# Expert stage: paced issue of the first list's row scatter from the GpSimd queue, using filler memsets

A Trainium2 kernel in raw Bass, reviewed for correctness before it was run.

## The reference

~~~python
import numpy as np
import jax
import jax.numpy as jnp
def _softmax(x, axis=-1):
    return jax.nn.softmax(x, axis=axis)
def _gelu(x):
    return jax.nn.gelu(x, approximate=True)
def _silu(x):
    return jax.nn.silu(x)
def _sigmoid(x):
    return jax.nn.sigmoid(x)
def _layernorm(x, axis=-1, eps=1e-05):
    m = jnp.mean(x, axis=axis, keepdims=True)
    v = jnp.var(x, axis=axis, keepdims=True)
    return (x - m) / jnp.sqrt(v + eps)
def _scatter_add(tgt, idx, src, axis=0):
    return tgt.at[idx].add(src)
def _segment_sum(src, seg, n):
    return jax.ops.segment_sum(src, seg, n)
kernel_name = 'mk_hybrid_d1_jaxref_r8_733ad4'
def setup_inputs(seed: int=0):
    np.random.seed(seed)
    _w = jnp.asarray
    def _L0_attn_a_setup():
        import jax, jax.numpy as jnp
        import numpy as np
        B, S, D = (2, 1024, 128)
        NH = 4
        DH = D // NH
        DHID = 2 * DH
        CHUNK = 256
        BASE_LR_INV = float(np.log(np.expm1(0.001)))
        NS_COEFFS = ((4.0848, -6.8946, 2.927), (3.9505, -6.3029, 2.6377), (3.7418, -5.5913, 2.3037), (2.8769, -3.1427, 1.2046), (2.8366, -3.0525, 1.2012))
        def rms_norm(x, w, eps=1e-06):
            return x * jax.lax.rsqrt(jnp.mean(x * x, axis=-1, keepdims=True) + eps) * w
        def l2_normalize(x):
            return x / (jnp.linalg.norm(x, axis=-1, keepdims=True) + 1e-05)
        def silu(x):
            return x * jax.nn.sigmoid(x)
        def newton_schulz5(G):
            trans = G.shape[1] > G.shape[2]
            X = jnp.swapaxes(G, 1, 2) if trans else G
            X = X / (jnp.linalg.norm(X, axis=(1, 2), keepdims=True) + 1e-07)
            for a, b, c in NS_COEFFS:
                A = X @ jnp.swapaxes(X, 1, 2)
                Bm = b * A + c * (A @ A)
                X = a * X + Bm @ X
            return jnp.swapaxes(X, 1, 2) if trans else X
        ks = jax.random.split(jax.random.key(seed), 8)
        f32 = jnp.float32
        return {'hidden_states': jax.random.normal(ks[0], (B, S, D), f32), 'qkv_w': jax.random.normal(ks[1], (3 * D, D), f32) / np.sqrt(D), 'q_norm_w': jnp.ones((D,), f32), 'k_norm_w': jnp.ones((D,), f32), 'lr_proj_w': jax.random.normal(ks[2], (3 * NH, D), f32) / np.sqrt(D), 'lr_proj_b': jnp.zeros((3 * NH,), f32), 'w0': jax.random.normal(ks[3], (NH, DHID, DH), f32) / np.sqrt(DH), 'w1': jax.random.normal(ks[4], (NH, DH, DHID), f32) / np.sqrt(DHID), 'w2': jax.random.normal(ks[5], (NH, DHID, DH), f32) / np.sqrt(DH)}
    _L0_attn_a_in = _L0_attn_a_setup()
    def _L0_attn_b_setup():
        import jax, jax.numpy as jnp
        import numpy as np
        N_HEADS = 16
        def _rope_cos_sin(hs, T, dtype):
            t = jnp.arange(1, T + 1, dtype=dtype)[:, None]
            i = jnp.arange(hs // 2, dtype=dtype)
            theta = (1.0 / 10000.0) ** (2.0 * i / hs)
            ang = t * theta
            return (jnp.cos(ang), jnp.sin(ang))
        def _apply_rope(u, cos, sin):
            ue = u[..., ::2]
            uo = u[..., 1::2]
            real = cos * ue - sin * uo
            out = jnp.stack([real, jnp.zeros_like(real)], axis=-1)
            return out.reshape(u.shape)
        key = jax.random.key(seed)
        ks = jax.random.split(key, 6)
        B, T, H = (2, 256, 128)
        scale = 0.02
        return {'x': jax.random.normal(ks[0], (B, T, H), dtype=jnp.float32), 'Wq': jax.random.normal(ks[1], (H, H), dtype=jnp.float32) * scale, 'bq': jnp.zeros((H,), dtype=jnp.float32), 'Wk': jax.random.normal(ks[2], (H, H), dtype=jnp.float32) * scale, 'bk': jnp.zeros((H,), dtype=jnp.float32), 'Wv': jax.random.normal(ks[3], (H, H), dtype=jnp.float32) * scale, 'bv': jnp.zeros((H,), dtype=jnp.float32), 'Wo': jax.random.normal(ks[4], (H, H), dtype=jnp.float32) * scale, 'bo': jnp.zeros((H,), dtype=jnp.float32)}
    _L0_attn_b_in = _L0_attn_b_setup()
    def _L0_ffn_setup():
        import jax, jax.numpy as jnp
        import numpy as np
        NUM_EXPERTS = 8
        TOP_K = 2
        CAPACITY_FACTOR = 1.25
        key = jax.random.key(seed)
        ks = jax.random.split(key, 5)
        B, S, D, H, E = (4, 256, 128, 256, NUM_EXPERTS)
        scale = 0.02
        return {'x': jax.random.normal(ks[0], (B, S, D), dtype=jnp.float32), 'gate_w': jax.random.normal(ks[1], (E, D), dtype=jnp.float32) * scale, 'gate_proj_w': jax.random.normal(ks[2], (E, H, D), dtype=jnp.float32) * scale, 'up_proj_w': jax.random.normal(ks[3], (E, H, D), dtype=jnp.float32) * scale, 'down_proj_w': jax.random.normal(ks[4], (E, D, H), dtype=jnp.float32) * scale}
    _L0_ffn_in = _L0_ffn_setup()
    _d = {'L0_attn_a_hidden_states': _L0_attn_a_in['hidden_states'], 'L0_attn_a_qkv_w': _L0_attn_a_in['qkv_w'], 'L0_attn_a_q_norm_w': _L0_attn_a_in['q_norm_w'], 'L0_attn_a_k_norm_w': _L0_attn_a_in['k_norm_w'], 'L0_attn_a_lr_proj_w': _L0_attn_a_in['lr_proj_w'], 'L0_attn_a_lr_proj_b': _L0_attn_a_in['lr_proj_b'], 'L0_attn_a_w0': _L0_attn_a_in['w0'], 'L0_attn_a_w1': _L0_attn_a_in['w1'], 'L0_attn_a_w2': _L0_attn_a_in['w2'], 'L0_attn_b_Wq': _L0_attn_b_in['Wq'], 'L0_attn_b_bq': _L0_attn_b_in['bq'], 'L0_attn_b_Wk': _L0_attn_b_in['Wk'], 'L0_attn_b_bk': _L0_attn_b_in['bk'], 'L0_attn_b_Wv': _L0_attn_b_in['Wv'], 'L0_attn_b_bv': _L0_attn_b_in['bv'], 'L0_attn_b_Wo': _L0_attn_b_in['Wo'], 'L0_attn_b_bo': _L0_attn_b_in['bo'], 'L0_ffn_gate_w': _L0_ffn_in['gate_w'], 'L0_ffn_gate_proj_w': _L0_ffn_in['gate_proj_w'], 'L0_ffn_up_proj_w': _L0_ffn_in['up_proj_w'], 'L0_ffn_down_proj_w': _L0_ffn_in['down_proj_w']}
    _x0 = _d['L0_attn_a_hidden_states']
    _d['L0_attn_a_hidden_states'] = jax.random.normal(jax.random.fold_in(jax.random.key(seed), 1), (4, 1024, 128), dtype=_x0.dtype)
    del _x0
    return _d
def reference(L0_attn_a_hidden_states, L0_attn_a_qkv_w, L0_attn_a_q_norm_w, L0_attn_a_k_norm_w, L0_attn_a_lr_proj_w, L0_attn_a_lr_proj_b, L0_attn_a_w0, L0_attn_a_w1, L0_attn_a_w2, L0_attn_b_Wq, L0_attn_b_bq, L0_attn_b_Wk, L0_attn_b_bk, L0_attn_b_Wv, L0_attn_b_bv, L0_attn_b_Wo, L0_attn_b_bo, L0_ffn_gate_w, L0_ffn_gate_proj_w, L0_ffn_up_proj_w, L0_ffn_down_proj_w):
    def _L0_attn_a_ref(hidden_states, qkv_w, q_norm_w, k_norm_w, lr_proj_w, lr_proj_b, w0, w1, w2):
        import jax, jax.numpy as jnp
        import numpy as np
        B, S, D = (2, 1024, 128)
        NH = 4
        DH = D // NH
        DHID = 2 * DH
        CHUNK = 256
        BASE_LR_INV = float(np.log(np.expm1(0.001)))
        NS_COEFFS = ((4.0848, -6.8946, 2.927), (3.9505, -6.3029, 2.6377), (3.7418, -5.5913, 2.3037), (2.8769, -3.1427, 1.2046), (2.8366, -3.0525, 1.2012))
        def rms_norm(x, w, eps=1e-06):
            return x * jax.lax.rsqrt(jnp.mean(x * x, axis=-1, keepdims=True) + eps) * w
        def l2_normalize(x):
            return x / (jnp.linalg.norm(x, axis=-1, keepdims=True) + 1e-05)
        def silu(x):
            return x * jax.nn.sigmoid(x)
        def newton_schulz5(G):
            trans = G.shape[1] > G.shape[2]
            X = jnp.swapaxes(G, 1, 2) if trans else G
            X = X / (jnp.linalg.norm(X, axis=(1, 2), keepdims=True) + 1e-07)
            for a, b, c in NS_COEFFS:
                A = X @ jnp.swapaxes(X, 1, 2)
                Bm = b * A + c * (A @ A)
                X = a * X + Bm @ X
            return jnp.swapaxes(X, 1, 2) if trans else X
        b, s, d = hidden_states.shape
        qkv = hidden_states @ qkv_w.T
        q, k, v = jnp.split(qkv, 3, axis=-1)
        q = rms_norm(q, q_norm_w)
        k = rms_norm(k, k_norm_w)
        def to_heads(x):
            return x.reshape(b, s, NH, DH).transpose(0, 2, 1, 3).reshape(b * NH, s, DH)
        q = l2_normalize(to_heads(q))
        k = l2_normalize(to_heads(k))
        v = to_heads(v)
        lr = jax.nn.softplus(hidden_states @ lr_proj_w.T + lr_proj_b + BASE_LR_INV)
        lr = lr.reshape(b, s, NH, 3).transpose(0, 2, 1, 3).reshape(b * NH, s, 3)
        W0 = jnp.tile(w0, (b, 1, 1))
        W1 = jnp.tile(w1, (b, 1, 1))
        W2 = jnp.tile(w2, (b, 1, 1))
        n0 = jnp.linalg.norm(W0, axis=2, keepdims=True)
        n1 = jnp.linalg.norm(W1, axis=2, keepdims=True)
        n2 = jnp.linalg.norm(W2, axis=2, keepdims=True)
        nc = s // CHUNK
        def chunked(x):
            return x.reshape(b * NH, nc, CHUNK, -1).transpose(1, 0, 2, 3)
        qc, kc, vc, lrc = (chunked(q), chunked(k), chunked(v), chunked(lr))
        def renorm(w, n):
            return w / (jnp.linalg.norm(w, axis=2, keepdims=True) + 1e-05) * n
        def step(carry, xs):
            W0, W1, W2 = carry
            qi, ki, vi, li = xs
            l0, l1, l2 = (li[..., 0], li[..., 1], li[..., 2])
            gq = silu(jnp.einsum('bhd,bcd->bhc', W0, qi))
            hq = jnp.einsum('bhd,bcd->bhc', W2, qi)
            o = jnp.einsum('boh,bhc->bco', W1, gq * hq)
            gba = jnp.einsum('bhd,bcd->bhc', W0, ki)
            hbm = jnp.einsum('bhd,bcd->bhc', W2, ki)
            sg = silu(gba)
            hidden = sg * hbm
            dhid = jnp.einsum('boh,bco->bhc', W1, vi)
            dhbm = dhid * sg
            dgate = dhid * hbm
            sig = jax.nn.sigmoid(gba)
            dgba = dgate * sig * (1 + gba * (1 - sig))
            dw1 = jnp.einsum('bco,bhc,bc->boh', vi, hidden, l1)
            dw0 = jnp.einsum('bhc,bcd,bc->bhd', dgba, ki, l0)
            dw2 = jnp.einsum('bhc,bcd,bc->bhd', dhbm, ki, l2)
            dw0, dw1, dw2 = (newton_schulz5(dw0), newton_schulz5(dw1), newton_schulz5(dw2))
            W0 = renorm(W0 + dw0, n0)
            W1 = renorm(W1 + dw1, n1)
            W2 = renorm(W2 + dw2, n2)
            return ((W0, W1, W2), o)
        _, os_ = jax.lax.scan(step, (W0, W1, W2), (qc, kc, vc, lrc))
        out = os_.transpose(1, 0, 2, 3).reshape(b * NH, s, DH)
        return out.reshape(b, NH, s, DH).transpose(0, 2, 1, 3).reshape(b, s, d)
    def _L0_attn_b_ref(x, Wq, bq, Wk, bk, Wv, bv, Wo, bo):
        import jax, jax.numpy as jnp
        import numpy as np
        N_HEADS = 16
        def _rope_cos_sin(hs, T, dtype):
            t = jnp.arange(1, T + 1, dtype=dtype)[:, None]
            i = jnp.arange(hs // 2, dtype=dtype)
            theta = (1.0 / 10000.0) ** (2.0 * i / hs)
            ang = t * theta
            return (jnp.cos(ang), jnp.sin(ang))
        def _apply_rope(u, cos, sin):
            ue = u[..., ::2]
            uo = u[..., 1::2]
            real = cos * ue - sin * uo
            out = jnp.stack([real, jnp.zeros_like(real)], axis=-1)
            return out.reshape(u.shape)
        B, T, H = x.shape
        nh = N_HEADS
        hs = H // nh
        def proj(W, b):
            y = jnp.einsum('bth,oh->bto', x, W) + b
            return y.reshape(B, T, nh, hs).transpose(0, 2, 1, 3)
        Q = proj(Wq, bq)
        K = proj(Wk, bk)
        V = proj(Wv, bv)
        cos, sin = _rope_cos_sin(hs, T, x.dtype)
        Q = _apply_rope(Q, cos, sin)
        K = _apply_rope(K, cos, sin)
        scores = jnp.einsum('bhqd,bhkd->bhqk', Q, K) * (1.0 / jnp.sqrt(jnp.asarray(hs, x.dtype)))
        causal = jnp.tril(jnp.ones((T, T), dtype=bool))
        scores = jnp.where(causal, scores, jnp.asarray(-10000000000.0, x.dtype))
        att = jax.nn.softmax(scores, axis=-1)
        y = jnp.einsum('bhqk,bhkd->bhqd', att, V)
        y = y.transpose(0, 2, 1, 3).reshape(B, T, H)
        return jnp.einsum('bth,oh->bto', y, Wo) + bo
    def _L0_ffn_ref(x, gate_w, gate_proj_w, up_proj_w, down_proj_w):
        import jax, jax.numpy as jnp
        import numpy as np
        NUM_EXPERTS = 8
        TOP_K = 2
        CAPACITY_FACTOR = 1.25
        B, S, D = x.shape
        E, K = (NUM_EXPERTS, TOP_K)
        T = B * S
        xf = x.reshape(T, D)
        logits = xf @ gate_w.T
        probs = jax.nn.softmax(logits, axis=-1)
        top_p, top_i = jax.lax.top_k(probs, K)
        w = top_p / (jnp.sum(top_p, axis=-1, keepdims=True) + 1e-09)
        capacity = int(CAPACITY_FACTOR * T / E)
        oh = jax.nn.one_hot(top_i, E, dtype=jnp.int32)
        rank = jnp.cumsum(oh, axis=0) - 1
        my_rank = jnp.sum(rank * oh, axis=-1)
        keep = (my_rank < capacity).astype(w.dtype)
        comb = jnp.einsum('tk,tke->te', w * keep, oh.astype(w.dtype))
        out = jnp.zeros_like(xf)
        for e in range(E):
            g = jax.nn.silu(xf @ gate_proj_w[e].T)
            u = xf @ up_proj_w[e].T
            y = g * u @ down_proj_w[e].T
            out = out + comb[:, e:e + 1] * y
        return out.reshape(B, S, D)
    x = L0_attn_a_hidden_states
    x = x + _L0_attn_a_ref(_layernorm(x, axis=-1), L0_attn_a_qkv_w, L0_attn_a_q_norm_w, L0_attn_a_k_norm_w, L0_attn_a_lr_proj_w, L0_attn_a_lr_proj_b, L0_attn_a_w0, L0_attn_a_w1, L0_attn_a_w2)
    x = x + _L0_ffn_ref(_layernorm(x, axis=-1), L0_ffn_gate_w, L0_ffn_gate_proj_w, L0_ffn_up_proj_w, L0_ffn_down_proj_w)
    x = x + _L0_attn_b_ref(_layernorm(x, axis=-1), L0_attn_b_Wq, L0_attn_b_bq, L0_attn_b_Wk, L0_attn_b_bk, L0_attn_b_Wv, L0_attn_b_bv, L0_attn_b_Wo, L0_attn_b_bo)
    x = x + _L0_ffn_ref(_layernorm(x, axis=-1), L0_ffn_gate_w, L0_ffn_gate_proj_w, L0_ffn_up_proj_w, L0_ffn_down_proj_w)
    return x
_drawn_inputs = setup_inputs
def setup_inputs(seed=0):
    import zlib
    import numpy as np
    out = dict(_drawn_inputs(seed))
    spreads = {'L0_attn_a_q_norm_w': (1.0, 0.6),
     'L0_attn_a_k_norm_w': (1.0, 0.6),
     'L0_attn_a_lr_proj_b': (0.0, 0.8),
     'L0_attn_b_bq': (0.0, 0.8),
     'L0_attn_b_bk': (0.0, 0.8),
     'L0_attn_b_bv': (0.0, 0.319),
     'L0_attn_b_bo': (0.0, 0.1)}
    factors = {'L0_attn_a_qkv_w': 3.211,
     'L0_attn_a_lr_proj_w': 4.31,
     'L0_attn_a_w0': 3.553,
     'L0_attn_a_w1': 3.625,
     'L0_attn_a_w2': 3.532,
     'L0_attn_b_Wq': 8.0,
     'L0_attn_b_Wk': 8.0,
     'L0_attn_b_Wv': 8.0,
     'L0_ffn_gate_w': 5.689,
     'L0_ffn_gate_proj_w': 4.97,
     'L0_ffn_up_proj_w': 4.962,
     'L0_ffn_down_proj_w': 4.965}
    for name, (base, spread) in spreads.items():
        noise = np.random.default_rng([zlib.crc32(name.encode()), seed]).standard_normal(out[name].shape)
        drawn = base * np.exp(spread * noise) if base else spread * noise
        out[name] = jnp.asarray(drawn.astype(out[name].dtype))
    for name, factor in factors.items():
        out[name] = (out[name] * factor).astype(out[name].dtype)
    return out
~~~

## The kernel before

This version passed the check below.

Parts that the change does not touch are left out, as marked.

~~~python
import concourse.bass as bass
from concourse import mybir
import math
from contextlib import ExitStack
F32, F32R, BF16, I32 = mybir.dt.float32, mybir.dt.float32r, mybir.dt.bfloat16, mybir.dt.int32
ALU = mybir.AluOpType
ACT = mybir.ActivationFunctionType
AX = mybir.AxisListType
P = 128
BATCH, SEQ, D = 4, 1024, 128
TOKENS = BATCH * SEQ
LN_EPS = 1e-5
EXPERTS = 8
CAPACITY = int(1.25 * TOKENS / EXPERTS)
GROUP = 512
BUFFERS = 2
TILES = SEQ // P
HEADS, HS = 16, 8
ROT = HS // 2
QUAD = 4
SCORE_SCALE = float(HS) ** -0.5
FW_HEADS, FW_D, FW_HID = 4, 32, 64
CHUNK = 256
CHUNKS = SEQ // CHUNK
BASE_LR_INV = math.log(math.expm1(0.001))
NEWTON = ((4.0848, -6.8946, 2.927), (3.9505, -6.3029, 2.6377), (3.7418, -5.5913, 2.3037),
          (2.8769, -3.1427, 1.2046), (2.8366, -3.0525, 1.2012))
MASKED = -1e30
def fast_weight_stage(nc, x_in, x_out, w_in, lr_bias, norm_w, w_start, consts, expert):
    H, HID, DH = FW_HEADS, FW_HID, FW_D
    L, W = 3 * FW_HEADS, 3 * D + 3 * FW_HEADS
    CT = 2 * BATCH
    ctx = ExitStack()
    with ctx:
        sb = lambda n, shape, dt=F32: ctx.enter_context(nc.sbuf_tensor(f"fw_{n}", shape, dt))
        sem = lambda n: ctx.enter_context(nc.semaphore(f"fw_{n}"))
# ... lines 37 to 73 left out
        X = sb("X", [P, 3, BATCH, HID])
        Y = [sb(f"Y{e}", [P, 3, BATCH // 2, P]) for e in range(2)]
# ... lines 76 to 86 left out
        banks = ctx.enter_context(nc.psum_tensor("fw_banks", [P, 8, 512], F32))
# ... lines 88 to 100 left out
        IT = len(NEWTON)
        QUERY_AT = {1: 1, 3: 2}
        BANKS = (0, 5)
        SPARE = 6
        LAST = CHUNKS - 1
        zeros = sb("zeros", [P, ZEROS])
        zeros_set = sem("zeros_set")
        SETUP = 6
# ... lines 109 to 153 left out
        def _(pool):
# ... lines 155 to 201 left out
            for c in range(LAST):
                for b in range(BATCH):
                    s = b % 2
                    pool.wait_ge(sg_done, c * BATCH + b + 1)
                    if c >= 1 and b == 0:
                        pool.wait_ge(xy_psum, c * (IT * 3 + 3))
                    nc.gpsimd.tensor_tensor(hidden[b % 3], sg[s], hb[s], ALU.mult)
# ... lines 209 to 336 left out
        def _(pe):
# ... lines 338 to 427 left out
            for c in range(LAST):
# ... lines 429 to 445 left out
                for it in range(IT):
# ... lines 447 to 456 left out
                    if it == 1:
                        pe.wait_ge(raw_done, (c + 2) * CT)
                    if it == 2 and c + 1 < LAST:
                        pe.wait_ge(o_done, c * BATCH + 2)
                        turn(c + 1, 2)
                    if it == 3 and c + 1 < LAST:
                        pe.wait_ge(t_done, turns(c) + 2)
                    if it in QUERY_AT:
# ... lines 465 to 497 left out
        def _(dve):
# ... lines 499 to 621 left out
            for c in range(LAST):
# ... lines 623 to 652 left out
                for it in range(IT):
# ... lines 654 to 657 left out
                    for g in range(3):
                        add_scaled(it, g)
                        dve.drain()
                        polynomial(it, step, g)
                        if g == 0 and it in QUERY_AT:
                            query_product(c, QUERY_AT[it])
                    if it in QUERY_AT:
# ... lines 665 to 703 left out
LISTS = 2 * EXPERTS
SLOTS = LISTS * CAPACITY
LIST_TILES = CAPACITY // P
BLOCKS = ((0, 3), (3, LIST_TILES))
ZEROS = 8 * D
def expert_weights(nc, ctx, whole, gate_proj, up_proj, down_proj, cleared):
    sb = lambda n, dt=F32, of=ctx: of.enter_context(nc.sbuf_tensor(f"expert_{n}", [P, EXPERTS, 2 * P], dt))
# ... lines 711 to 713 left out
    return {
# ... lines 715 to 717 left out
        "loaded": ctx.enter_context(nc.semaphore("expert_weights_loaded")),
        "cleared": ctx.enter_context(nc.semaphore("expert_buffers_cleared")), "to_clear": cleared,
    }
class LateSums:
    def __init__(self, nc, ctx, results, x_out):
        sb = lambda n, shape, dt=F32: ctx.enter_context(nc.sbuf_tensor(f"late_{n}", shape, dt))
        sem = lambda n: ctx.enter_context(nc.semaphore(f"late_{n}"))
        tile_count = TOKENS // P
        self.nc, self.results, self.x_out = nc, results, x_out
        self.xb = sb("xb", [P, tile_count, D])
        self.fetched = {}
        self.share = sb("share", [P, tile_count, 2])
        self.fetch_i = [sb(f"fetch_i{b}", [P, TILES, 2], I32) for b in range(BATCH)]
        self.rows_fetched = [sem(f"rows_fetched{b}") for b in range(BATCH)]
        self.rows_summed, self.rows_stored = sem("rows_summed"), sem("rows_stored")
    def fetch(self, pool, b):
        for j in range(TILES):
            pool.indirect_dma_start(self.fetched[b][:, j * D:(j + 1) * D], None, self.results, bass.IndirectOffsetOnAxis(ap=self.fetch_i[b][:, j, 1:2], axis=0)).then_inc(self.rows_fetched[b], 16)
    def add(self, dve, b):
        dve.wait_ge(self.rows_fetched[b], TILES * 16)
        dve.drain()
        for j in range(TILES):
            t = b * TILES + j
            last = self.nc.vector.scalar_tensor_tensor(self.xb[:, t], self.fetched[b][:, j * D:(j + 1) * D], self.share[:, t, 1:2], self.xb[:, t], ALU.mult, ALU.add)
        last.then_inc(self.rows_summed, 1)
    def store(self, sp, b):
        sp.wait_ge(self.rows_summed, b + 1)
        sp.dma_start(self.x_out.rearrange("b (j p) d -> b p j d", p=P)[b], self.xb[:, b * TILES:(b + 1) * TILES]).then_inc(self.rows_stored, 16)
def expert_stage(nc, name, x_in, x_out, slots, results, gate_w, weights, consts, late=None):
    quarters, tiles, TILE_COUNT = BATCH, TILES, TOKENS // P
    PER = len(BLOCKS)
    blocks = LISTS * PER
    RING = 6
    Y_RING = 4
    ctx = ExitStack()
    with ctx:
        sb = lambda n, shape, dt=F32: ctx.enter_context(nc.sbuf_tensor(f"{name}_{n}", shape, dt))
        ps = lambda n, shape: ctx.enter_context(nc.psum_tensor(f"{name}_{n}", shape, F32))
        sems = []
        def sem(n):
            sems.append(nc.alloc_semaphore(name=f"{name}_{n}"))
            return sems[-1]
        wg_hi, wg_lo, wu_hi, wu_lo, wd = (weights[n] for n in ("wg_hi", "wg_lo", "wu_hi", "wu_lo", "wd"))
        wr = sb("wr", [P, EXPERTS])
        ident = sb("ident", [P, P])
        tri_f = sb("tri_f", [P, P])
        tri = sb("tri", [P, P], BF16)
        ones = sb("ones", [P, P], BF16)
        rev = sb("rev", [P, 4, EXPERTS])
        negh = sb("negh", [P, tiles])
        base = sb("base", [P, 2, EXPERTS])
        spare_slot = sb("spare_slot", [P, TILE_COUNT, 2])
        spare_slot_i = sb("spare_slot_i", [P, TILE_COUNT, 2], I32)
        base_i = sb("base_i", [P, 2, EXPERTS], I32)
        xb = late.xb if late else sb("xb", [P, TILE_COUNT, D])
        rows = sb("rows", [P, TILE_COUNT, D])
        stats = sb("stats", [P, tiles, 6])
        mv = sb("mv", [P, quarters, tiles, 2])
        vareps = sb("vareps", [P, tiles])
        rstd = sb("rstd", [P, quarters, tiles])
        shift = sb("shift", [P, quarters, tiles])
        xT = [sb(f"xT{s}", [P, 2, 512]) for s in range(2)]
        lmax = sb("lmax", [P, tiles])
        lsub = sb("lsub", [P, tiles, EXPERTS])
        prob = sb("prob", [P, tiles, EXPERTS])
        probs2 = sb("probs2", [P, tiles, EXPERTS])
        psum_ = sb("psum_", [P, tiles])
        eq = sb("eq", [P, tiles, EXPERTS])
        pick = sb("pick", [P, tiles])
        top = sb("top", [P, 2, tiles])
        chosen = sb("chosen", [P, tiles + 1, 2, EXPERTS], BF16)
        wsum = sb("wsum", [P, tiles])
        rank = sb("rank", [P, tiles, 2, EXPERTS])
        carry = sb("carry", [P, 2, EXPERTS])
        within = sb("within", [P, tiles, 2, EXPERTS])
        kept = sb("kept", [P, tiles, 2])
        place = sb("place", [P, tiles, 2])
        place_i = [sb(f"place_i{b}", [P, tiles, 2], I32) for b in range(quarters)]
        fetch = sb("fetch", [P, tiles, 2])
        fetch_i = late.fetch_i if late else [sb(f"fetch_i{b}", [P, tiles, 2], I32) for b in range(quarters)]
        share = late.share if late else sb("share", [P, TILE_COUNT, 2])
        xs = [sb(f"xs{s}", [P, LIST_TILES, D]) for s in range(RING)]
        xT_hi = [sb(f"xT_hi{s}", [P, 512], F32R) for s in range(2)]
        xT_lo = [sb(f"xT_lo{s}", [P, 512], F32R) for s in range(2)]
        gated = [sb(f"gated{k}", [P, 512]) for k in range(2)]
        hid = [[sb(f"hid{s}{k}", [P, 512]) for k in range(2)] for s in range(2)]
        ys = [sb(f"ys{s}", [P, LIST_TILES, D]) for s in range(Y_RING)]
        fetched = [sb("fetched0", [P, TILE_COUNT, D]), sb("fetched1", [P, TILES if late else TILE_COUNT, D])]
        if late:
            late.fetched[0] = fetched[1][:].rearrange("p j d -> p (j d)")
        ps_t = [ps(f"ps_t{s}", [P, 512]) for s in range(2)]
        ps_g = [ps(f"ps_g{k}", [P, 512]) for k in range(2)]
        ps_u = [ps(f"ps_u{k}", [P, 512]) for k in range(2)]
        ps_y = [ps(f"ps_y{s}", [P, 4, D]) for s in range(2)]
        logits = [ps_g[s][:, 0:tiles * EXPERTS].rearrange("p (j e) -> p j e", e=EXPERTS) for s in range(2)]
        counts_all = [ps_u[s][:, 0:(tiles + 1) * 2 * EXPERTS].rearrange("p (j k e) -> p j k e", k=2, e=EXPERTS) for s in range(2)]
        weights_in, x_loaded = sem("weights_in"), [sem(f"x_loaded{b}") for b in range(quarters)]
        setup, iotas, tri_cast = sem("setup"), sem("iotas"), sem("tri_cast")
        stats_done, rstd_done, xn_done, xt_psum, xt_done = sem("stats_done"), sem("rstd_done"), sem("xn_done"), sem("xt_psum"), sem("xt_done")
        logits_done, lsub_done, exp_done, chosen_done, ranks_done, ranks_read, placed = (
            sem(n) for n in ("logits_done", "lsub_done", "exp_done", "chosen_done", "ranks_done", "ranks_read", "placed"))
        slots_written = [sem(f"slots_written{k}") for k in range(2)]
        xs_loaded = [sem(f"xs_loaded{s}") for s in range(RING)]
        t_psum, hi_done, lo_done = sem("t_psum"), sem("hi_done"), sem("lo_done")
        gu_done, silu_done, hid_done, y_psum, y_done = sem("gu_done"), sem("silu_done"), sem("hid_done"), sem("y_psum"), sem("y_done")
        y_stored = [sem(f"y_stored{s}") for s in range(Y_RING)]
        fetches, summed, stored = [[sem(f"fetched{k}{b}") for b in range(quarters)] for k in range(2)], sem("summed"), sem("stored")
        SETUP = 4
        block = ctx.enter_context(nc.Block())
        by_quarter = lambda t: t.rearrange("b (j p) d -> b p j d", p=P)
        @block.sync
        def _(sp):
            for b in range(2):
                sp.dma_start(xb[:, b * tiles:(b + 1) * tiles], by_quarter(x_in)[b]).then_inc(x_loaded[b], 16)
            for dst, src in ((wr, gate_w), (ident, consts["ident"]), (tri_f, consts["tri"]), (rev, consts["rev"])):
                sp.dma_start(dst[:], src).then_inc(weights_in, 16)
            for b in range(2, quarters):
                sp.dma_start(xb[:, b * tiles:(b + 1) * tiles], by_quarter(x_in)[b]).then_inc(x_loaded[b], 16)
            def load(i):
                if i % EXPERTS == 0:
                    sp.wait_ge(slots_written[i // EXPERTS], TILE_COUNT * 16)
                if i >= RING:
                    sp.wait_ge(t_psum, (i - RING + 1) * PER)
                sp.dma_start(xs[i % RING][:], slots[i * CAPACITY:(i + 1) * CAPACITY].rearrange("(j p) n -> p j n", p=P)).then_inc(xs_loaded[i % RING], 16)
            for i in range(RING):
                load(i)
            for i in range(LISTS):
                for n, (first, end) in enumerate(BLOCKS):
                    sp.wait_ge(y_done, i * PER + n + 1)
                    rows_of = i % EXPERTS * CAPACITY
                    sp.dma_start(results[i // EXPERTS][rows_of + first * P:rows_of + end * P].rearrange("(j p) d -> p j d", p=P), ys[i % Y_RING][:, first:end]).then_inc(y_stored[i % Y_RING], 16)
                ahead = RING if i + RING < EXPERTS else 3
                if i + ahead < LISTS and (ahead == RING or i + ahead >= EXPERTS):
                    load(i + ahead)
            if late:
                late.store(sp, 0)
                sp.wait_ge(late.rows_stored, 16)
                return
            for b in range(quarters):
                sp.wait_ge(summed, b + 1)
                sp.dma_start(by_quarter(x_out)[b], xb[:, b * tiles:(b + 1) * tiles]).then_inc(stored, 16)
            sp.wait_ge(stored, quarters * 16)
        @block.gpsimd
        def _(pool):
            pool.memset(negh[:], -0.5).then_inc(setup, 1)
            pool.memset(ones[:], 1.0).then_inc(setup, 1)
            pool.memset(carry[:], 0.0).then_inc(setup, 1)
            pool.memset(chosen[:], 0.0).then_inc(setup, 1)
            pool.iota(spare_slot_i[:], [[P, TILE_COUNT], [TOKENS, 2]], base=SLOTS, channel_multiplier=1).then_inc(iotas, 1)
            pool.iota(base_i[:], [[EXPERTS * CAPACITY, 2], [CAPACITY, EXPERTS]], base=-1, channel_multiplier=0).then_inc(iotas, 1)
            pool.wait_ge(setup, SETUP)
            def rsqrt(b):
                pool.wait_ge(stats_done, b + 1)
                pool.drain()
                nc.gpsimd.tensor_scalar(vareps[:], mv[:, b, :, 1], LN_EPS, None, ALU.add)
                pool.drain()
                power = nc.gpsimd.tensor_tensor(rstd[:, b], vareps[:], negh[:], ALU.pow)
                if b == 0:
                    power.then_inc(rstd_done, 1)
                else:
                    pool.drain()
                    nc.gpsimd.tensor_tensor(shift[:, b], mv[:, b, :, 0], rstd[:, b], ALU.mult)
                    pool.drain()
                    nc.gpsimd.tensor_scalar(shift[:, b], shift[:, b], -1.0, None, ALU.mult).then_inc(rstd_done, 1)
            for b in range(quarters):
                rsqrt(b)
            GROUP_OF = 4
            def behind_lists(first_list, group):
                if group == 1:
                    pool.wait_ge(lo_done, first_list * PER + 1)
                if group > 1:
                    pool.wait_ge(y_done, first_list * PER + (group - 1 if group < 4 else 2 * (group - 2)))
            pool.wait_ge(weights["cleared"], len(weights["to_clear"]) * 16)
            for k in range(2):
                for b in range(quarters):
                    if k == 0:
                        pool.wait_ge(placed, b + 1)
                    for j in range(tiles):
                        if k == 1 and j % GROUP_OF == 0:
                            behind_lists(0, 2 * b + j // GROUP_OF)
                        pool.indirect_dma_start(slots, bass.IndirectOffsetOnAxis(ap=place_i[b][:, j, k:k + 1], axis=0), rows[:, b * tiles + j], None).then_inc(slots_written[k], 16)
            for k in range(2):
                for s in range(Y_RING):
                    pool.wait_ge(y_stored[s], (k + 1) * (EXPERTS // Y_RING) * PER * 16)
                if late and k == 1:
                    late.fetch(pool, 0)
                    return
                for b in range(quarters):
                    for j in range(tiles):
                        if k == 0 and j % GROUP_OF == 0:
                            behind_lists(EXPERTS, 2 * b + j // GROUP_OF)
                        pool.indirect_dma_start(fetched[k][:, b * tiles + j], None, results[k], bass.IndirectOffsetOnAxis(ap=fetch_i[b][:, j, k:k + 1], axis=0)).then_inc(fetches[k][b], 16)
        @block.scalar
        def _(act):
            act.wait_ge(weights_in, 4 * 16)
            nc.scalar.activation(tri[:], tri_f[:], ACT.Copy).then_inc(tri_cast, 1)
            def copy_xt(b):
                for h in range(2):
                    act.wait_ge(xt_psum, 2 * b + h + 1)
                    if b >= 2 and h == 0:
                        act.wait_ge(logits_done, b - 1)
                    nc.scalar.activation(xT[b % 2][:, h], ps_t[h][:], ACT.Copy).then_inc(xt_done, 1)
            def normalize(b):
                act.wait_ge(rstd_done, b + 1)
                for j in range(tiles):
                    t = b * tiles + j
                    last = nc.scalar.activation(rows[:, t], xb[:, t], ACT.Identity, bias=shift[:, b, j:j + 1], scale=rstd[:, b, j:j + 1])
                last.then_inc(xn_done, 1)
            copy_xt(0)
            normalize(1)
            for b in range(quarters):
                if b == 1:
                    normalize(2)
                if b == 2:
                    normalize(3)
                act.wait_ge(lsub_done, b + 1)
                nc.scalar.activation(prob[:], lsub[:], ACT.Exp).then_inc(exp_done, 1)
                if b + 1 < quarters:
                    copy_xt(b + 1)
            def hi(n):
                first, end = BLOCKS[n % PER]
                size = P * (end - first)
                act.wait_ge(t_psum, n + 1)
                if n >= 2:
                    act.wait_ge(gu_done, 2 * (n - 1))
                nc.scalar.activation(xT_hi[n % 2][:, 0:size], ps_t[n % 2][:, 0:size], ACT.Copy).then_inc(hi_done, 1)
            def copy_y(n):
                i, (first, end) = n // PER, BLOCKS[n % PER]
                act.wait_ge(y_psum, n + 1)
                if i >= Y_RING and first == 0:
                    act.wait_ge(y_stored[i % Y_RING], i // Y_RING * PER * 16)
                nc.scalar.activation(ys[i % Y_RING][:, first:end], ps_y[n % 2][:, 0:end - first], ACT.Copy).then_inc(y_done, 1)
            hi(0)
            for n in range(blocks):
                first, end = BLOCKS[n % PER]
                size = P * (end - first)
                for k in range(2):
                    act.wait_ge(gu_done, 2 * n + k + 1)
                    if n >= 1:
                        act.wait_ge(hid_done, 2 * (n - 1) + k + 1)
                    nc.scalar.activation(gated[k][:, 0:size], ps_g[k][:, 0:size], ACT.Silu).then_inc(silu_done, 1)
                    if k == 0 and n + 1 < blocks:
                        hi(n + 1)
                if n >= 1:
                    copy_y(n - 1)
            copy_y(blocks - 1)
        @block.tensor
        def _(pe):
            pe.wait_ge(weights_in, 4 * 16)
            pe.wait_ge(setup, SETUP)
            def transposes(b):
                pe.wait_ge(xn_done, b + 1)
                for h in range(2):
                    if b >= 1:
                        pe.wait_ge(xt_done, 2 * (b - 1) + h + 1)
                    for j in range(4):
                        last = nc.tensor.transpose(ps_t[h][:, j * P:(j + 1) * P], rows[:, b * tiles + 4 * h + j], ident[:])
                    last.then_inc(xt_psum, 1)
            def router(b):
                pe.wait_ge(xt_done, 2 * b + 2)
                if b >= 2:
                    pe.wait_ge(lsub_done, b - 1)
                for j in range(tiles):
                    last = nc.tensor.matmul(logits[b % 2][:, j, :], xT[b % 2][:, j // 4, (j % 4) * P:(j % 4 + 1) * P], wr[:], start=True, stop=True)
                last.then_inc(logits_done, 1)
            def ranks(b):
                pe.wait_ge(chosen_done, b + 1)
                pe.wait_ge(tri_cast, 1)
                if b >= 2:
                    pe.wait_ge(ranks_read, b - 1)
                out = counts_all[b % 2]
                nc.tensor.matmul(out, tri[:], chosen[:], start=True, stop=False)
                for i in range(tiles):
                    last = nc.tensor.matmul(out[:, i + 1:tiles + 1], ones[:],
                                            chosen[:, i].unsqueeze(1).broadcast_to([P, tiles - i, 2, EXPERTS]), start=False, stop=(i == tiles - 1))
                last.then_inc(ranks_done, 1)
            transposes(0)
            router(0)
            for b in range(quarters):
                if b + 1 < quarters:
                    transposes(b + 1)
                    router(b + 1)
                ranks(b)
            def turn(n):
                i, (first, end) = n // PER, BLOCKS[n % PER]
                if first == 0:
                    pe.wait_ge(xs_loaded[i % RING], (i // RING + 1) * 16)
                if n >= 2:
                    pe.wait_ge(lo_done, n - 1)
                for j in range(first, end):
                    last = nc.tensor.transpose(ps_t[n % 2][:, (j - first) * P:(j - first + 1) * P], xs[i % RING][:, j], ident[:])
                last.then_inc(t_psum, 1)
            def gate_up(n, k):
                e, (first, end) = n // PER % EXPERTS, BLOCKS[n % PER]
                size, half = P * (end - first), slice(k * P, (k + 1) * P)
                if k == 0:
                    pe.wait_ge(lo_done, n + 1)
                if n >= 1:
                    pe.wait_ge(hid_done, 2 * (n - 1) + k + 1)
                for out, w_hi, w_lo in ((ps_g[k], wg_hi, wg_lo), (ps_u[k], wu_hi, wu_lo)):
                    nc.tensor.matmul(out[:, 0:size], w_hi[:, e, half], xT_hi[n % 2][:, 0:size], start=True, stop=False)
                    nc.tensor.matmul(out[:, 0:size], w_hi[:, e, half], xT_lo[n % 2][:, 0:size], start=False, stop=False)
                    last = nc.tensor.matmul(out[:, 0:size], w_lo[:, e, half], xT_hi[n % 2][:, 0:size], start=False, stop=True)
                last.then_inc(gu_done, 1)
            def down(n):
                e, (first, end) = n // PER % EXPERTS, BLOCKS[n % PER]
                pe.wait_ge(hid_done, 2 * n + 2)
                if n >= 2:
                    pe.wait_ge(y_done, n - 1)
                for j in range(end - first):
                    for k in range(2):
                        last = nc.tensor.matmul(ps_y[n % 2][:, j], hid[n % 2][k][:, j * P:(j + 1) * P], wd[:, e, k], start=(k == 0), stop=(k == 1))
                last.then_inc(y_psum, 1)
            pe.wait_ge(ranks_read, quarters)
            turn(0)
            for n in range(blocks):
                if n + 1 < blocks:
                    turn(n + 1)
                gate_up(n, 0)
                gate_up(n, 1)
                if n >= 1:
                    down(n - 1)
            down(blocks - 1)
        @block.vector
        def _(dve):
            def statistics(b):
                dve.drain()
                dve.wait_ge(x_loaded[b], 16)
                for j in range(tiles):
                    nc.vector.bn_stats(stats[:, j], xb[:, b * tiles + j])
                dve.drain()
                for j in range(tiles):
                    last = nc.vector.bn_aggr(mv[:, b, j], stats[:, j])
                last.then_inc(stats_done, 1)
            def normalize_first():
                dve.wait_ge(rstd_done, 1)
                for j in range(tiles):
                    last = nc.vector.tensor_scalar(rows[:, j], xb[:, j], mv[:, 0, j, 0:1], rstd[:, 0, j:j + 1], ALU.subtract, ALU.mult)
                last.then_inc(xn_done, 1)
# ... lines 1057 to 1145 left out
            for n in range(blocks):
                first, end = BLOCKS[n % PER]
                size = P * (end - first)
                for k in range(2):
                    if k == 1 and n + 1 < blocks:
                        lo(n + 1)
                    dve.wait_ge(silu_done, 2 * n + k + 1)
                    if n >= 2:
                        dve.wait_ge(y_psum, n - 1)
                    nc.vector.tensor_tensor(hid[n % 2][k][:, 0:size], gated[k][:, 0:size], ps_u[k][:, 0:size], ALU.mult).then_inc(hid_done, 1)
            for k in range(2):
                if late and k == 1:
                    late.add(dve, 0)
                    return
# ... lines 1160 to 1169 left out
def causal_attention_stage(nc, x_in, x_out, w_qkv, b_qkv, w_o, b_o, consts, late):
    ctx = ExitStack()
    with ctx:
        sb = lambda n, shape, dt=F32: ctx.enter_context(nc.sbuf_tensor(f"att_{n}", shape, dt))
        ps = lambda n, shape: ctx.enter_context(nc.psum_tensor(f"att_{n}", shape, F32))
        sem = lambda n: ctx.enter_context(nc.semaphore(f"att_{n}"))
# ... lines 1176 to 1193 left out
        JH = TILES * HEADS
# ... lines 1195 to 1226 left out
        QUADS = HEADS // QUAD
        MAX_STEPS = [(1, 0), (2, 0), (4, 0), (3, 0), (5, 0), (6, 1), (6, 0), (7, 0), (7, 1), (0, 0), (4, 1), (5, 1)]
        MAX_SIZES = [min(512, P * (j + 1) - 512 * c) for j, c in MAX_STEPS]
        TOGETHER = [min(QUAD, 512 // size) if size <= 256 else 1 for size in MAX_SIZES]
        UNITS = [QUAD // g for g in TOGETHER]
        FIRST_UNIT = [sum(UNITS[:n]) for n in range(len(UNITS))]
        QUAD_UNITS = sum(UNITS)
        assert QUAD_UNITS % 2 == 0
        EXP_STEPS = [(c, i) for c in range(2) for i in range(4 * c + 4)]
        STEPS = len(MAX_STEPS)
        assert len(EXP_STEPS) == STEPS
        LEAD = 4
        LATE_ADDS = {0: 1, 5: 2, 8: 3}
        COMMON = {(1, "end"): "o1", (5, "end"): "o0", (10, "end"): "q2"}
        KEYS = [{(2, "mid"): "k", (3, "mid"): "q1"}, {(2, "mid"): "k", (2, "end"): "q1"}, {(4, "end"): "k", (6, "end"): "q1"}, {(2, "mid"): "k", (2, "end"): "q1"}]
        PREP = {(3, "mid"): "x0", (4, "mid"): "x1", (5, "mid"): "qk0", (6, "mid"): "qk1", (7, "mid"): "qk2", (8, "mid"): "qk3"}
        VALUES = {(5, "mid"): "v0", (6, "mid"): "v1"}
        OUTPUT = {(2, "end"): "y0", (3, "end"): "y1", (4, "mid"): "out0", (5, "mid"): "out1"}
        IN_ORDER = lambda place: (place[0], place[1] == "end")
        class Slot:
            def __init__(self, b, t, start, first=False, prep=False, output=False, last=False):
                self.b, self.t, self.G, self.start, self.first, self.prep, self.output = b, t, b * QUADS + t, start, first, prep, output
                self.more1, self.more2 = not (last and t == QUADS - 1), not (last and t >= QUADS - 2)
                places = {**COMMON, **KEYS[t], **(PREP if prep else {}), **(VALUES if t == QUADS - 1 and not last else {}), **(OUTPUT if output else {})}
                absent = (["o1"] if first else []) + ([] if self.more2 else ["k", "q1"]) + ([] if self.more1 else ["q2"])
                self.uses = {place: places[place] for place in sorted(places, key=IN_ORDER) if places[place] not in absent}
# ... lines 1253 to 1258 left out
        FIRST_USES = ["x0", "x1", "qk0", "qk1", "qk2", "qk3", "v0", "v1", "k", "q1", "k next", "q1 next", "q2"]
        first_count = FIRST_USES.index
        first_slot = Slot(0, 0, len(FIRST_USES), first=True)
        AHEAD = len(FIRST_USES) + len(first_slot.uses)
        def batch_slots(b, last=False, body=None):
            slots = []
            start = AHEAD + b * (BODY if body is None else body)
            for t in range(1, QUADS):
                slots.append(Slot(b, t, start, prep=(t == 1 and not last), last=last))
                start = start + len(slots[-1].uses)
            if not last:
                slots.append(Slot(b + 1, 0, start, output=True))
            return slots
        BODY = sum(len(slot.uses) for slot in batch_slots(0, body=0))
        TAIL_USES = ["o1", "y0", "y1", "out0", "out1"]
# ... lines 1274 to 1279 left out
        SETUP = 3
# ... lines 1281 to 1407 left out
        def _(act):
# ... lines 1409 to 1449 left out
            def slot(S):
                for n in range(STEPS):
# ... lines 1452 to 1454 left out
                    exponential(S.G, n, 1)
                    if n == 0 and not S.first:
                        copy_output(S.G - 1, 1)
                    if n == 0 and S.t == 0:
                        act.wait_ge(misc_free, 1 + S.start)
                        place_values(S.b)
                    if n == 4:
                        copy_output(S.G, 0)
                    if (n, "mid") in S.uses:
                        evacuate(S.uses[n, "mid"], S.count(S.uses[n, "mid"]), S.t, S.G)
                    if S.t == 2 and S.more2 and n == 1:
                        act.wait_ge(q_copied, S.G + 2)
                        act.wait_ge(q_split, S.b + 2)
                        stack_queries(0)
                        stack_queries(1)
                    if S.t == 2 and S.more2 and n == 2:
                        stack_queries(2).then_inc(q_stacked, 1)
                        act.wait_ge(k_split, S.b + 2)
                        stack_keys(0)
                    if S.t == 2 and S.more2 and n == 3:
                        stack_keys(1)
                        stack_keys(2).then_inc(k_stacked, 1)
# ... lines 1477 to 1502 left out
        def _(pe):
# ... lines 1504 to 1512 left out
            def produce(use, count, t, G):
# ... lines 1514 to 1517 left out
                elif use == "q2":
                    pe.wait_ge(max_stacked, G + 2)
                    to_misc(count, quad_rows_with_maxima(t + 1))
                elif use[0] == "o" and use[1:] in "01":
                    c = int(use[1])
                    pe.wait_ge(o_copied, 1 + (G * 2 + 1 if c == 0 else G * 2))
# ... lines 1524 to 1542 left out
            def max_step(G, t, n, heads=range(QUAD)):
# ... lines 1544 to 1546 left out
                for h in heads:
# ... lines 1548 to 1555 left out
                    for k in range(g):
                        last = nc.tensor.matmul(scores[:, k], q1T[t % 2][:, j * P:(j + 1) * P], kT[t][h + k][:, 512 * c:512 * c + size],
                                                start=not masked_at_once, stop=(k == g - 1) if masked_at_once else not diagonal)
                        if diagonal and not masked_at_once:
                            last = nc.tensor.matmul(scores[:, k, size - P:size], identb[:], mask[:, 0], start=False, stop=True)
                    last.then_inc(s1_done, 1)
            def exp_step(G, t, n, pair):
# ... lines 1563 to 1570 left out
                for h in range(2):
                    last = nc.tensor.matmul(scores[:, h], kT[t][2 * pair + h][:, i * P:(i + 1) * P], q2T[t % 2][:, first:first + size],
                                            start=not masked_at_once, stop=(h == 1) if masked_at_once else i < 4 * c)
                    if i >= 4 * c and not masked_at_once:
                        last = nc.tensor.matmul(scores[:, h, 0:P], identb[:], mask[:, 1], start=False, stop=True)
                last.then_inc(s2_done, 1)
# ... lines 1577 to 1586 left out
            def serve(S, use):
                if use == "x0":
                    pe.wait_ge(xn_done, S.b + 2)
                if use == "k" and S.t == 2:
                    pe.wait_ge(k_stacked, S.b + 2)
                    pe.wait_ge(q_stacked, S.b + 2)
                produce(use, S.count(use), S.t, S.G)
            def slot(S):
                pe.wait_ge(misc_free, 1 + S.start)
                for n in range(STEPS):
                    quad = S.maxima_of(n)
                    if quad and n == STEPS - LEAD:
                        pe.wait_ge(misc_free, 1 + S.count("q1") + 1)
                        pe.wait_ge(k_placed, (S.G + 3) * (QUAD * 16))
# ... lines 1601 to 1610 left out
                    if n >= 1:
                        if n == 1 and S.t == 0:
                            pe.wait_ge(v_placed, S.b + 1)
                        value_step(S.G, S.t, n - 1)
# ... lines 1615 to 1654 left out
        def _(dve):
# ... lines 1656 to 1705 left out
            def slot(S):
                for n in range(STEPS):
# ... lines 1708 to 1717 left out
                    if quad:
                        maxima(*quad, [3])
                    if n == STEPS - LEAD - 1 and S.more1:
                        negate_maxima(S.G + 1)
                    if S.prep and n == 0:
                        statistics(S.b + 1)
                    if S.first and n in LATE_ADDS:
                        late.add(dve, LATE_ADDS[n])
            nc.vector.engine_nop().then_inc(exp_done, BUFFERS)
# ... lines 1727 to 1760 left out
def block(nc, x, out, fast_qkv, fast_norm, fast_lr_bias, fast_start, att_qkv, att_bias, att_out, att_out_bias,
          router, gate_proj, up_proj, down_proj, ident, block_ones, tri, rev, mask, cs):
    consts = {"ident": ident, "block_ones": block_ones, "tri": tri, "rev": rev, "mask": mask, "cs": cs}
    scratch = lambda n, shape: nc.dram_tensor(n, shape, F32, kind="Internal").ap()
# ... lines 1765 to 1776 left out
def layouts(i):
# ... lines 1778 to 1783 left out
    def as_y(t):
        t = t.transpose(1, 0, 2).reshape(1, FW_HID, 1, FW_HEADS * FW_D)
        return np.tile(t, (2, 1, BATCH // 2, 1)).reshape(P, -1)
    def as_x(t):
        return np.tile(t.reshape(P, 1, FW_HID), (1, BATCH, 1)).reshape(P, -1)
# ... lines 1789 to 1803 left out
def constants():
# ... lines 1805 to 1811 left out
    return {
# ... lines 1813 to 1815 left out
        "rev": np.tile(np.arange(EXPERTS, 0, -1, dtype=f), (P, GROUP // P, 1)),
# ... lines 1817 to 1819 left out
def kernel(**inputs):
# ... lines 1821 to 1824 left out
    aps = {n: nc.dram_tensor(f"in_{n}", t.shape, mybir.dt.from_np(t.dtype), kind="ExternalInput").ap() for n, t in arrays.items()}
    out = nc.dram_tensor("out", (BATCH, SEQ, D), F32, kind="ExternalOutput").ap()
# ... lines 1827 to 1830 left out
~~~

## The change

The change spaces out the indirect DMAs that scatter the normalised rows into the first-choice expert lists. Before each group of four scatters of `k == 0`, GpSimd runs two filler memsets, so that the scatters do not all reach the DMA engines at once and other transfers can come in between. The filler writes into `hid[0][0]`, a buffer that holds nothing yet, because the expert loop only starts after every first-choice row has been scattered. No extra SBUF, semaphore or wait is needed.

~~~diff
--- before.py
+++ after.py
@@ -881,8 +881,9 @@
                     nc.gpsimd.tensor_scalar(shift[:, b], shift[:, b], -1.0, None, ALU.mult).then_inc(rstd_done, 1)
             for b in range(quarters):
                 rsqrt(b)
             GROUP_OF = 4
+            pause = hid[0][0]
             def behind_lists(first_list, group):
                 if group == 1:
                     pool.wait_ge(lo_done, first_list * PER + 1)
                 if group > 1:
@@ -892,8 +893,11 @@
                 for b in range(quarters):
                     if k == 0:
                         pool.wait_ge(placed, b + 1)
                     for j in range(tiles):
+                        if k == 0 and j % GROUP_OF == 0:
+                            pool.memset(pause[:], 0.0)
+                            pool.memset(pause[:], 0.0)
                         if k == 1 and j % GROUP_OF == 0:
                             behind_lists(0, 2 * b + j // GROUP_OF)
                         pool.indirect_dma_start(slots, bass.IndirectOffsetOnAxis(ap=place_i[b][:, j, k:k + 1], axis=0), rows[:, b * tiles + j], None).then_inc(slots_written[k], 16)
             for k in range(2):
~~~

## The check

The check is the build for the chip, then a run in the instruction-level simulator with its race detector on. The run must end, and the outputs must be finite and agree with the reference within bounds. The ways it can end:

A. it passes
B. a data race: two accesses to the same memory (SBUF, PSUM or DRAM) that nothing orders, a PSUM bank conflict among them
C. a semaphore race: a wait that different increments can meet, or an increment or clear that is not ordered with a wait and can change what the wait sees
D. deadlock or hang: instructions wait on each other for ever, whether the build finds the cycle, the simulator stops, or the run times out
E. NaN or inf turns up in an output or on the way
F. wrong values: finite, but they differ from the reference by more than the check allows
G. a read of memory that was never written or still holds another tile's data, or an access out of bounds
H. the build refuses the kernel: no space, an operand or instruction that the hardware rules do not allow, or a check of the builder such as low-precision accumulation
I. the chip stops the program with an error

## The review, before the run

**What is new.** `pause = hid[0][0]` is a `[P, 512]` F32 SBUF tensor. GpSimd now writes it in the `k == 0` scatter loop whenever `j % GROUP_OF == 0`. That is 4 quarters × 2 groups × 2 memsets = 16 writes per stage. None carries a `then_inc`, and no `pool.drain()` follows any of them.

**Counts, deadlock.** No wait or increment changed. `slots_written[0]` still receives 32 × 16 and SP still waits for `TILE_COUNT * 16`. The memsets wait on nothing, so they cannot close a cycle. Safe.

**Build.** The destination is SBUF and F32 with a constant value, the same form as `pool.memset(negh[:], -0.5)`. Nothing is allocated. Safe.

**Values.** The zeros would matter only if they landed after the multiply for n = 0 that writes `hid[0][0]`. That multiply waits for `silu_done`, which follows `gu_done`, `lo_done`, `t_psum`, `xs_loaded[0]` and finally `slots_written[0]` at 512. The last memsets (b = 3, j = 4) are issued before the last four scatters. In time they end long before, so wrong values or NaN are unlikely. Every multiply overwrites the columns that `down` reads, so no stale zeros are used.

**Stage boundary.** The filler touches `hid` earlier in the stage than before. `rows`, `stats` and `xb` are also written early in the same block, so the reuse of SBUF across stages was already relied on. Safe as far as shown.

**Memset against memset.** The two calls stand back to back on the same 512 columns, and nothing separates one group's pair from the next except DMA issues and, between quarters, the wait for `placed`. The surrounding code does not trust program order on one engine. `rsqrt` drains between its dependent operations. It also drains before rewriting `vareps`, which the previous `pow` reads. `statistics` likewise starts with `dve.drain()` before `stats` is rewritten. If the detector needs a drain for such same-engine reuse, the second memset is an unordered write after a write.

**Memset against the DVE write.** This is the place that deserves the least trust. The only path from the last memset to `nc.vector.tensor_tensor(hid[n % 2][k]...)` runs through the indirect DMAs issued after it:

- The DMA's completion increments `slots_written[0]`. It does not report that an earlier GpSimd compute instruction has finished.
- The scatters read `rows` and `place_i`, not `pause`, so no data dependency ties them to the memset.
- The Trainium skill (PSUM page) says a semaphore update marks completion of the instruction it is attached to. It adds that an increment on a trailing sequencer instruction does not prove that earlier engine work is done.
- The skill's GPSIMD page says consecutive Pool instructions are not a barrier between the Q7 cores. SWDGE descriptors come from a pair of cores, while the memset covers all 128 partitions on eight cores.

After the loop GpSimd only waits and issues more DMAs, so no later drain or increment repairs this. The chain from `slots_written[0]` to the DVE orders the DMAs but not the memsets. PE's read of `hid[0][0]` in `down(0)` inherits the same gap.

**What would save it.** The detector might treat one engine's writes as ordered among themselves and let a DMA inherit everything issued before it on its queue. Both pairs would then be ordered and the version would pass. The existing drains speak against that. A `pool.drain()` after each memset, or an increment on the last memset that the DVE waits for before n = 0, would close the gap for certain.

**Other buffers.** `rows`, `place_i`, `slots`, the PSUM banks and the `behind_lists` waits for `k == 1` are untouched.

Chances: A 0.34, B 0.60, C 0.01, D 0.01, E 0.01, F 0.01, G 0.01, H 0.01, I 0.00.

Forecast: B.

## The result

The version failed with a data race.

~~~text
RaceCondition: Single-core race (core 0)
WRITE(moe1_hid00) without proper synchronization with prior op WRITE(moe1_hid00) which is Pool instruction #145, but this WRITE is only synchronized with Pool instructions through #143.
Prior Instruction I-3626 :  PL Memset wait:S[moe1_placed]>=1 out=[dt.float32@moe1_hid00_set:[[512, 128], [1, 512]]] mode=Const constant=0 
Current Instruction I-3627 :  PL Memset out=[dt.float32@moe1_hid00_set:[[512, 128], [1, 512]]] mode=Const constant=0 
~~~

## The repair

A later version passed the same check. Against the failing version:

~~~diff
--- before.py
+++ after.py
@@ -753,18 +753,19 @@
     with ctx:
         sb = lambda n, shape, dt=F32: ctx.enter_context(nc.sbuf_tensor(f"{name}_{n}", shape, dt))
         ps = lambda n, shape: ctx.enter_context(nc.psum_tensor(f"{name}_{n}", shape, F32))
         sems = []
         def sem(n):
             sems.append(nc.alloc_semaphore(name=f"{name}_{n}"))
             return sems[-1]
         wg_hi, wg_lo, wu_hi, wu_lo, wd = (weights[n] for n in ("wg_hi", "wg_lo", "wu_hi", "wu_lo", "wd"))
         wr = sb("wr", [P, EXPERTS])
+        pause = sb("pause", [P, 1024])
         ident = sb("ident", [P, P])
         tri_f = sb("tri_f", [P, P])
         tri = sb("tri", [P, P], BF16)
         ones = sb("ones", [P, P], BF16)
         rev = sb("rev", [P, 4, EXPERTS])
         negh = sb("negh", [P, tiles])
         base = sb("base", [P, 2, EXPERTS])
         spare_slot = sb("spare_slot", [P, TILE_COUNT, 2])
         spare_slot_i = sb("spare_slot_i", [P, TILE_COUNT, 2], I32)
@@ -876,32 +877,31 @@
                     power.then_inc(rstd_done, 1)
                 else:
                     pool.drain()
                     nc.gpsimd.tensor_tensor(shift[:, b], mv[:, b, :, 0], rstd[:, b], ALU.mult)
                     pool.drain()
                     nc.gpsimd.tensor_scalar(shift[:, b], shift[:, b], -1.0, None, ALU.mult).then_inc(rstd_done, 1)
             for b in range(quarters):
                 rsqrt(b)
             GROUP_OF = 4
-            pause = hid[0][0]
             def behind_lists(first_list, group):
                 if group == 1:
                     pool.wait_ge(lo_done, first_list * PER + 1)
                 if group > 1:
                     pool.wait_ge(y_done, first_list * PER + (group - 1 if group < 4 else 2 * (group - 2)))
             pool.wait_ge(weights["cleared"], len(weights["to_clear"]) * 16)
             for k in range(2):
                 for b in range(quarters):
                     if k == 0:
                         pool.wait_ge(placed, b + 1)
                     for j in range(tiles):
                         if k == 0 and j % GROUP_OF == 0:
-                            pool.memset(pause[:], 0.0)
+                            pool.drain()
                             pool.memset(pause[:], 0.0)
                         if k == 1 and j % GROUP_OF == 0:
                             behind_lists(0, 2 * b + j // GROUP_OF)
                         pool.indirect_dma_start(slots, bass.IndirectOffsetOnAxis(ap=place_i[b][:, j, k:k + 1], axis=0), rows[:, b * tiles + j], None).then_inc(slots_written[k], 16)
             for k in range(2):
                 for s in range(Y_RING):
                     pool.wait_ge(y_stored[s], (k + 1) * (EXPERTS // Y_RING) * PER * 16)
                 if late and k == 1:
                     late.fetch(pool, 0)
~~~

## Which parts matter

Each of these was run through the same check:

- only the part of the repair at lines 762 to 762 (from `ident = sb("ident", [P, P])`) of the failing version: failed with a data race, as before
- only the part of the repair at lines 898 to 898 (from `pool.memset(pause[:], 0.0)`) of the failing version: failed with a data race, as before
- the repair without its part at lines 885 to 885 (from `pause = hid[0][0]`) of the failing version: failed with a data race, as before
- the repair without its part at lines 898 to 898 (from `pool.memset(pause[:], 0.0)`) of the failing version: failed with a data race ("RaceCondition: Single-core race (core 0) / WRITE(moe1_pause) without proper synchronization with prior op WRITE(moe1_pause) which is Pool instruction #145, but this WRITE is only synchronized with Pool instructions through #143. / Prior Instruction I-3626 :  PL Memset wait:S[moe1_placed]>=1 out=[dt.float32@moe1_pause_set:[[1024, 128], [1, 1024]]] mode=Const constant=0 ")

## Why

**The fault.** `pause = hid[0][0]` makes the filler and the expert loop share one buffer. The scatter loop then runs two adjacent statements, `pool.memset(pause[:], 0.0)` and `pool.memset(pause[:], 0.0)`, over the same 512 columns on all 128 partitions. Nothing stands between them: no `pool.drain()`, no increment, no wait.

**How the message arises.** The prior instruction, I-3626, carries `wait:S[moe1_placed]>=1`. That threshold comes from `pool.wait_ge(placed, b + 1)` with b = 0, and the first instruction behind that wait is the first memset at j = 0. I-3627, the next number, is the second memset of that pair, on `moe1_hid00` with the same access pattern. The tool counts the prior write as Pool instruction #145 and finds the current write synchronised only through #143. Program order on GpSimd is therefore not accepted as completion order. Which Pool instructions #143 and #144 are is not shown.

**A second open pair.** The last memset, at b = 3 and j = 4, is followed only by indirect DMAs and waits. The vector engine later writes `nc.vector.tensor_tensor(hid[n % 2][k][:, 0:size], ...)` at n = 0, k = 0, which is the same buffer. Its chain of waits leads back to `slots_written[0]`. That semaphore is raised by the scatters, and GpSimd neither drains nor waits for the last memset before it issues them, so it does not report that the memset has finished.

**What the repair does.** Two parts are needed, and the part runs show it.

- Replacing the first memset by `pool.drain()` orders each memset behind the one before it. Without this part, the repair fails on two adjacent writes to `moe1_pause`, again #145 against #143. A private buffer alone does not help.
- Removing `pause = hid[0][0]` and adding `pause = sb("pause", [P, 1024])` takes the filler off the expert loop's buffer. With the drain in place but the alias kept, the kernel still fails with a data race, both when the drain part is applied alone and when the repair omits only the removal of the alias.

The text of those last two races is not printed. Reading the code, the memsets are then separated by drains, and the pair left over is the last memset against the vector write. That attribution is an inference.

The allocation alone changes nothing, because the later assignment inside the GpSimd function makes `pause` a local name for `hid[0][0]` there; that run failed too. The width of 1024 keeps the filler at the size of the two former memsets of 512. Nothing shows that the width matters to the race.

**Cure or silence.** Both parts are cures: one adds an ordering, the other removes a shared buffer. The drain makes the engine finish before it overwrites, and the private buffer has no other user within the stage. The last memset still has no drain behind it in the GpSimd function, but nothing printed here reads or rewrites `pause` after it.

**What stays open.** Keeping `hid[0][0]` with one drain before each memset and another after the last one, ahead of the remaining scatters, might also pass; not run.

## On a chip

The reported pair would do no visible harm: both memsets write zeros to the same bytes, and by the GPSIMD page of the Trainium skill each Q7 core handles its own partitions and starts the next instruction after its share of the last one. A late memset could in principle overwrite the first products in `hid[0][0]`, but by the code four scatters, a list load, transposes, matmuls and an activation lie in between, so harm is very unlikely. Nothing was run on a chip.

## The review in hindsight

The forecast of B was right, and the review named the pair that the tool reported: "the second memset is an unordered write after a write". The deciding step was to read the drains in `rsqrt` and `statistics` as evidence that program order on one engine does not count as order.

The order of suspicion did not match the message. The review put "the least trust" in the memset against the vector write and made the memset pair conditional on "If the detector needs a drain". The drain before `stats` is rewritten, which the review itself cites, already pointed to the answer, and the first memset pair comes earliest in the run. The second pair fits the runs that kept the alias, though no message confirms it.

One suggested fix was incomplete. Of "an increment on the last memset that the DVE waits for before n = 0" the review said that it "would close the gap for certain", but it leaves the two adjacent memsets unordered. The run that gave the filler a private buffer but no drain failed on exactly that pair.

## What to carry to other kernels

In hand-synchronised code under this check, two GpSimd compute instructions that write the same bytes need a drain, or a wait by GpSimd that covers the first one's completion, between them, even when they are adjacent and write the same constant. When filler or delay instructions are added, check them as real accesses: first against themselves, then against every other user of the buffer they borrow. A DMA's completion semaphore does not by itself report that a compute instruction issued earlier on the same queue has finished. Giving filler a buffer of its own removes the second kind of conflict but not the first.
